# A change to a kernel

A Trainium2 kernel in raw Bass. Each change is traced through the code before it is run; then its result is given, and at the end why.

## The inputs

From the reference program:

~~~python
kernel_name = 'mk_gnn_preln_d1_gnn_r8_7dddfc'
_drawn_inputs = setup_inputs
def setup_inputs(seed: int=0):
    np.random.seed(seed)
    _w = jnp.asarray
    def _rec_inputs():
        import jax
        import jax.numpy as jnp
        _gk = jax.random.key(seed)
        x = -0.0003713 + 1 * jax.random.normal(jax.random.fold_in(_gk, 1), (6250, 256), jnp.float32)
        _s = jax.random.randint(jax.random.fold_in(_gk, 2), (50000,), 0, 6250, jnp.int32)
        _d = jax.random.randint(jax.random.fold_in(_gk, 3), (50000,), 0, 6250, jnp.int32)
        _loop = jnp.arange(6250, dtype=jnp.int32)
        src = jnp.concatenate([_s, _d, _loop])
        dst = jnp.concatenate([_d, _s, _loop])
        _o = jnp.argsort(dst, stable=True)
        src = src[_o]
        dst = dst[_o]
        return (x, src, dst)
    x, src, dst = _rec_inputs()
    def _L0_gnn_setup():
        import jax, jax.numpy as jnp
        import numpy as np
        N, E, D, K, L = (6250, 200000, 256, 4, 2)
        TAU = 1.0
        def _scatter_mean(src, row, num_segments):
            sums = jax.ops.segment_sum(src, row, num_segments=num_segments)
            cnt = jax.ops.segment_sum(jnp.ones((src.shape[0],), dtype=src.dtype), row, num_segments=num_segments)
            return sums / jnp.maximum(cnt, 1.0)[:, None]
        key = jax.random.key(seed)
        k1, k2, k3, k4, k5 = jax.random.split(key, 5)
        x = jax.random.normal(k1, (N, D), dtype=jnp.float32)
        edge_index = jax.random.randint(k2, (2, E), 0, N, dtype=jnp.int64)
        lim_w = float(np.sqrt(6.0 / (2 * D + D)))
        W = jax.random.uniform(k3, (L, K, 2 * D, D), minval=-lim_w, maxval=lim_w, dtype=jnp.float32)
        lim_e = float(np.sqrt(1.0 / D))
        envW = jax.random.uniform(k4, (L, D, K), minval=-lim_e, maxval=lim_e, dtype=jnp.float32)
        envb = jax.random.uniform(k5, (L, K), minval=-lim_e, maxval=lim_e, dtype=jnp.float32)
        return {'x': x, 'edge_index': edge_index, 'W': W, 'envW': envW, 'envb': envb}
    _L0_gnn_all = _L0_gnn_setup()
    _L0_gnn_in = {k: v for k, v in _L0_gnn_all.items() if k in ('W', 'envW', 'envb')}
    del _L0_gnn_all
    return {'x': x, 'src': src, 'dst': dst, 'L0_gnn_W': _L0_gnn_in['W'], 'L0_gnn_envW': _L0_gnn_in['envW'], 'L0_gnn_envb': _L0_gnn_in['envb']}
def setup_inputs(seed=0):
    import zlib
    import numpy as np
    out = dict(_drawn_inputs(seed))
    spreads = {}
    factors = {'L0_gnn_envb': 4.672}
    for name, (base, spread) in spreads.items():
        noise = np.random.default_rng([zlib.crc32(name.encode()), seed]).standard_normal(out[name].shape)
        drawn = base * np.exp(spread * noise) if base else spread * noise
        out[name] = jnp.asarray(drawn.astype(out[name].dtype))
    for name, factor in factors.items():
        out[name] = (out[name] * factor).astype(out[name].dtype)
    return out
~~~

## The kernel

This version passes the check below. Parts that the changes do not touch are left out, as marked.

~~~python
from contextlib import ExitStack
import concourse.bass as bass
from concourse import mybir
P = 128
ALU = mybir.AluOpType
ACT = mybir.ActivationFunctionType
AX = mybir.AxisListType
F32 = mybir.dt.float32
BF16 = mybir.dt.bfloat16
F16 = mybir.dt.float16
F32R = mybir.dt.float32r
I32 = mybir.dt.int32
# ... lines 13 to 17 left out
UT = 2
RU = 12
LOAD = 7
PER_ROUND = 2
WIN = 5
PAIRS_IN = (7, 6)
# ... lines 24 to 26 left out
LO_BITS = 15
HIGH_BITS = -(1 << 12)
STAGE = 4
def gnn_kernel(nc, x, src, dst, W, envW, envb, out):
    N, D = x.shape
    E = src.shape[0]
# ... lines 33 to 35 left out
    NB = -(-N // P)
    TAIL = N - (NB - 1) * P
    R = (NB - 1) // (PER_ROUND + 1)
    SPARSE = R * PER_ROUND + 1
    DENSE = R
    R_ALL = (NB - 1) // PER_ROUND
    assert SPARSE + DENSE == NB and L == 2 and TAIL < P
    assert R_ALL * PER_ROUND + 1 == NB
    U = -(-E // (P * UT * RU)) * RU
    TURNS_ALL = U // RU
    TILES = U * UT
    PAIRS = TILES // 2
    STREAM = (NB - 1) * (U - 1) + U
# ... lines 49 to 51 left out
    XG = -(-NB // LOAD)
    HALF = K * D // 2
    assert PAIRS <= HALF
    WPB = -(-P // WIN)
    WPAIRS = WPB // 2
    WINS = DENSE * WPB
    WC = next(c for c in range(1, 99) if DENSE % c == 0 and WINS // c <= P)
    WP = WINS // WC
    KEYS = NB * WIN
    assert WPB % 2 == 0 and sum(PAIRS_IN) == WPAIRS and len(PAIRS_IN) == PER_ROUND and 2 * KEYS <= 512
    assert WINS <= HALF and E >= P
    DIV = 1024 // WIN + 1
    assert all((b * DIV) >> 10 == b // WIN for b in range(P))
    ROW = 2 * D + 2
# ... lines 66 to 71 left out
    BP = 0
    DM = NB + 1
    RR = DM + R_ALL + 2
    TT = RR + 1
    PN = TT + 1
# ... lines 77 to 81 left out
    def sem(name):
        return ctx.enter_context(nc.semaphore(name))
    def take(eng, s, n=1):
        eng.wait_ge(s, n)
        eng.sem_inc(s, -n)
    with ctx:
        zp_dram = [nc.dram_tensor(f"zp{l}_dram", (NB * P, 2 * D), F32).ap() for l in range(L)]
        a_dram = nc.dram_tensor("a_dram", (DENSE, P, NB * P), U8).ap()
        src_dram = nc.dram_tensor("src_dram", (P, TILES), I32).ap()
        zp = sb("zp", [P, NB, ROW], F32R)
# ... lines 92 to 98 left out
        key_w = sb("key_w", [P, WINS], F16)
        lo_w = sb("lo_w", [P, WINS], F16)
# ... lines 101 to 103 left out
        plan = sb("plan", [1, PN], I32)
# ... lines 105 to 116 left out
        mix = sb("mix", [P, D])
        z_out = sb("z_out", [P, D])
        parts = sb("parts", [P, 2 * D])
        x_in = parts[:, 0:D]
        nodes = sb("nodes", [P, P])
        flag = sb("flag", [1, 4])
        turns_f = sb("turns_f", [1, 4])
        round_no = sb("round_no", [1, R_ALL + 2])
        agg_ps = psum("agg_ps", [P, 2, 512])
        turn_ps = psum("turn_ps", [P, 2, DC, P])
        lg_ps = psum("lg_ps", [P, 512])
        mix_ps = [psum(f"mix{i}_ps", [P, HALF]) for i in range(2)]
        win_ps = [psum(f"win{i}_ps", [P, 512]) for i in range(2)]
# ... lines 130 to 133 left out
        s_w = [sem(f"weights{l}_loaded") for l in range(L)]
        s_x = [sem(f"x{g}_loaded") for g in range(XG)]
        s_pad = sem("pads_written")
# ... lines 137 to 142 stand in the diff
        s_moved = sem("turned_edges_moved")
        s_srcst = sem("turned_src_stored")
        s_cmp = sem("firsts_compared")
# ... lines 146 to 152 left out
        s_wturn = sem("window_edges_turned")
# ... lines 154 to 156 left out
        s_aggr = sem("x_mean_var_ready")
        s_std = sem("x_std_ready")
        s_norm = sem("norm_terms_ready")
# ... lines 160 to 165 stand in the diff
        s_gath = [[sem(f"unit{k}_gathered{l}") for k in range(RU)] for l in range(L)]
        s_idx = [[sem(f"idx_staged{l}_{h}") for h in range(2)] for l in range(L)]
        s_landed = [sem(f"units_landed{l}") for l in range(L)]
        s_free = [sem(f"units_free{l}") for l in range(L)]
        s_ones = sem("ring_ones_written")
# ... lines 171 to 175 left out
        s_win = [sem(f"window_pair{p}_summed") for p in range(2)]
        s_wfree = [sem(f"window_pair{p}_free") for p in range(2)]
# ... lines 178 to 204 left out
        s_zload = [sem(f"z1_parts{g}_loaded") for g in range(XG)]
# ... lines 206 to 214 left out
        with edge_ctx:
# ... lines 216 to 229 left out
            XB = 4
            xs = ed("xs", [P, XB, LOAD, D])
            src_t = ed("src_t", [P, TILES], I32)
            block_end = ed("block_end", [P, NB])
            win_edge = ed("win_edge", [P, DENSE, WPB])
            win_base = parts[:, 0:WINS]
# ... lines 236 to 244 left out
            cf = mean[0:1, 0:NB + 2]
            turn_row = turn_ps[0:1, :, :, :].rearrange("o a c n -> o (a c n)")[:, 0:WINS]
            all_lo = z_out[0:1, P:P + NB]
            lohi = turned_m[0:1, :, 0:NB]
            lohi2 = mix[0:1, 0:2 * NB].rearrange("o (h n) -> o h n", h=2)
            ints = turned_z[0:1, :, 0:NB].bitcast(I32)
# ... lines 251 to 255 left out
            high = [spare[:, i * LOAD * D:(i + 1) * LOAD * D].rearrange("p (t d) -> p t d", d=D) for i in range(2)]
# ... lines 257 to 286 left out
            def xrange(g):
                return g * LOAD, min((g + 1) * LOAD, NB)
            def value(t):
                return rows_of(t // LOAD)[:, t % LOAD, :]
            with nc.Block() as block:
                @block.sync
                def _(sp):
                    def load_x(g):
                        a, b = xrange(g)
                        full = b - 1 if b == NB else b
                        if b == NB:
                            sp.dma_start(rows_of(g)[0:TAIL, b - 1 - a, :], x[(NB - 1) * P:N, :]).then_inc(s_x[g], 16)
                        if full > a:
                            sp.dma_start(rows_of(g)[:, 0:full - a, :], x[a * P:full * P, :].rearrange(
                                "(t p) d -> p t d", p=P)).then_inc(s_x[g], 16)
                    sp.wait_ge(s_pad, 1)
                    load_edges(sp, src_i, src, 0, s_src)
                    for g in range(3):
                        load_x(g)
                    sp.wait_ge(s_pad, 2)
                    load_edges(sp, dst_i, dst, 0, s_dst)
                    sp.wait_ge(s_pad, 3)
                    load_edges(sp, nxt_i, dst, 1, s_nxt)
                    sp.dma_start(envb_sb[0:1, :, :], envb.rearrange("(o l) k -> o l k", o=1)).then_inc(s_env, 16)
                    for l in range(L):
                        with nc.allow_non_contiguous_dma(reason="16-byte rows, once"):
                            sp.dma_start(envw_sb[:, l, :, :], envW[l].rearrange(
                                "(c p) k -> p c k", p=P)).then_inc(s_env, 16)
                    load_x(XB - 1)
                    for g in range(XG):
                        a, b = xrange(g)
# ... lines 318 to 324 stand in the diff
                    sp.dma_start(src_dram, src_t[:]).then_inc(s_srcst, 16)
                @block.gpsimd
                def _(pool):
                    last = CH - 1
                    nc.gpsimd.memset(src_i[:, last, :], 0).then_inc(s_pad, 1)
                    nc.gpsimd.memset(dst_i[:, last, :], NO_NODE).then_inc(s_pad, 1)
                    nc.gpsimd.memset(ident[:], 0.0).then_inc(s_pool0, 1)
# ... lines 332 to 343 left out
                    nc.gpsimd.iota(win_edge[:], pattern=[[P, DENSE], [WIN, WPB]], base=SPARSE * P, channel_multiplier=0,
                                   allow_small_or_imprecise_dtypes=True).then_inc(s_const, 1)
                    count_up(win_base, KEYS, WINS, SPARSE * WPB * KEYS).then_inc(s_const, 1)
                    count_up(all_lo, U - 1, NB, 0).then_inc(s_const, 1)
                    count_up(round_no[:], 1, R_ALL + 2, 0).then_inc(s_const, 1)
                    nc.gpsimd.memset(zp[:, :, 2 * D:].bitcast(F32), 1.0).then_inc(s_const, 1)
                    count_up(key16[:], 1, KEYS, 0).then_inc(s_const, 1)
# ... lines 351 to 361 left out
                def _(dve):
                    def settle(ins):
                        ins.then_inc(s_vec, 1)
                        take(dve, s_vec)
                    def row_stats(g):
                        a, b = xrange(g)
# ... lines 368 to 373 left out
                    def row_norms(g):
                        a, b = xrange(g)
# ... lines 376 to 378 left out
                        nc.vector.scalar_tensor_tensor(out=nbias[:, a:b], in0=mv[:, a:b, 0], scalar=-1.0,
                                                       in1=rstd[:, a:b], op0=ALU.mult,
                                                       op1=ALU.mult).then_inc(s_norm, 1)
                    def take_high(g):
                        a, b = xrange(g)
                        what = rows_of(g)[:, 0:b - a, :]
                        if g >= 2:
                            dve.wait_ge(s_highst, g - 1)
                            dve.wait_ge(s_low, g - 1)
# ... lines 388 to 393 stand in the diff
                        nc.vector.tensor_tensor(zp[:, a:b, D:2 * D], rows_of(g)[:, 0:b - a, :], high[g % 2][:, 0:b - a, :],
                                                ALU.subtract).then_inc(s_low, 1)
                    def compare_firsts():
# ... lines 397 to 400 left out
                        for c in range(CH):
                            for h in range(2):
                                nc.vector.tensor_scalar(compared[:, c, h, :].rearrange("p (a b) -> p a b", b=WPB),
                                                        win_edge[0:PR, :, :],
                                                        dst_f[:, c, h * P:h * P + 1], None,
                                                        ALU.is_gt).then_inc(s_cmp, 1)
                    def window_starts():
                        dve.wait_ge(s_thr, 1)
                        settle(nc.vector.tensor_scalar(start_f[:], win_ps[0][0:WP, 0:WC], -1.0, 0.0, ALU.add, ALU.max))
                        settle(nc.vector.tensor_scalar(start_f[:], start_f[:], float(P), float(E - P), ALU.mult,
                                                       ALU.min))
                        nc.vector.tensor_copy(thr[:], win_ps[1][0:WP, 0:WC])
# ... lines 413 to 422 left out
                    def window_edges():
                        dve.wait_ge(s_winld, 2 * 16 * WC)
                        nc.vector.tensor_copy(win_f[0][:], win_src[:]).then_inc(s_winf, 1)
                        nc.vector.tensor_copy(win_f[1][:], win_dst[:]).then_inc(s_winf, 1)
                    def compare_blocks():
                        for c in range(CH):
                            nc.vector.tensor_scalar(dst_f[:, c, 0:NB], block_end[0:PR, :], dst_f[:, c, 0:1], None,
                                                    ALU.is_gt).then_inc(s_cmp2, 1)
                    def move_turned(i):
                        table, h = (src_t, dst_t)[i // 2], i % 2
                        dve.wait_ge(s_turned, i + 1)
                        to = table[:, 0:TILES].rearrange("p (v h) -> p v h", h=2)[:, :, h]
                        if i < 2:
                            nc.vector.tensor_copy(to, mix_ps[h][:, 0:PAIRS]).then_inc(s_moved, 1)
                        else:
                            nc.vector.tensor_scalar(to, mix_ps[h][:, 0:PAIRS], float(FAR), None,
                                                    ALU.min).then_inc(s_moved, 1)
                    def sum_falls():
                        dve.wait_ge(s_nxt, edge_dmas(1))
                        dve.wait_ge(s_turned, 2)
                        settle(nc.vector.tensor_tensor(fall, dst_i, nxt_i, ALU.is_gt))
                        settle(nc.vector.reduce_sum(falls[:, 0:1], fall, AX.XY))
# ... lines 445 to 475 stand in the diff
                    move_turned(1)
                    dve.wait_ge(s_moved, 2)
                    nc.vector.tensor_copy(gather_idx[:], src_t[:, 0:SLOTS])
                    for g in range(XG):
# ... lines 480 to 485 left out
                        if g == ROWS_AT - 1:
                            compare_firsts()
                        if g == ROWS_AT:
# ... lines 489 to 504 stand in the diff
                    def roots(g):
                        a, b = xrange(g)
                        act.wait_ge(s_aggr, b)
                        nc.scalar.activation(std[:, a:b], mv[:, a:b, 1], ACT.Sqrt, bias=eps[:, 0:1]).then_inc(s_std, 1)
                    def place_high(g):
                        a, b = xrange(g)
                        act.wait_ge(s_high, g + 1)
                        nc.scalar.activation(zp[:, a:b, 0:D], high[g % 2][:, 0:b - a, :], ACT.Copy).then_inc(s_highst, 1)
                    nc.scalar.activation(warm[:], eps[0:1, :], ACT.Sqrt)
                    roots(0)
                    for g in range(XG):
                        a, b = xrange(g)
                        act.wait_ge(s_norm, 2 * g + 2)
# ... lines 518 to 524 stand in the diff
                    place_high(XG - 1)
                @block.tensor
                def _(pe):
                    pe.wait_ge(s_const, CONSTS)
                    def turn_edges(i):
                        edges, h = (src_f, dst_f)[i // 2], i % 2
                        pe.wait_ge((s_srcf, s_dstf)[i // 2], 1)
                        if i >= 2:
                            pe.wait_ge(s_moved, i - 1)
# ... lines 534 to 542 left out
                    for c in range(WC):
                        for i in range(CH):
                            for h in range(2):
                                pe.matmul(win_ps[0][0:WP, c:c + 1], compared[:, i, h, of_block(c)],
# ... lines 547 to 557 left out
                    for i in range(2):
                        pe.wait_ge(s_winf, i + 1)
                        for c in range(WC):
                            mm = pe.transpose(win_ps[i][:, of_block(c)], win_f[i][:, c, :], ident[0:WP, 0:WP])
                    mm.then_inc(s_wturn, 1)
                    counts = lg_ps[0:1, 0:NB + 2]
# ... lines 564 to 569 left out
                    pe.wait_ge(s_moved, 4)
# ... lines 571 to 574 left out
        def mb(name, shape, dt=F32):
            return main_ctx.enter_context(nc.sbuf_tensor(name, shape, dt))
        STRAIGHT, PLACES = 9, 10
        EARLY = 8
        with main_ctx:
            ring = mb("ring", [P, RU, UT, ROW], F32R)
# ... lines 581 to 587 stand in the diff
            def turns_of(eng):
                units = eng.value_load(plan[0:1, TT:TT + 1], min_val=2 * RU, max_val=STREAM + RU - 1)
                return nc.s_assert_within(eng.snap(units // RU), 2, -(-STREAM // RU),
                                          skip_runtime_bounds_check_because="units + RU - 1 over RU")
            def sparse_block(eng, r, i):
                return nc.s_assert_within(eng.snap(r * PER_ROUND + i), 0, NB - 1,
                                          skip_runtime_bounds_check_because="rounds * blocks_per_round < NB")
            def dense_block(eng, dn):
                return eng.snap(dn + SPARSE)
            def table_no(value):
                return nc.s_assert_within(value, 0, DENSE - 1, skip_runtime_bounds_check_because="loaded so")
            def dense_no(eng, r):
                return eng.value_load(plan[0:1, bass.ds(r + DM, 1)], min_val=0, max_val=DENSE - 1)
            def units_of(eng, blk):
                packed = eng.value_load(plan[0:1, bass.ds(blk + BP, 1)], min_val=1 << LO_BITS,
                                        max_val=(STREAM << LO_BITS) + STREAM)
                lo = nc.s_assert_within(eng.snap(packed % (1 << LO_BITS)), 0, STREAM - 1,
                                        skip_runtime_bounds_check_because="packed so")
                hi = nc.s_assert_within(eng.snap(packed >> LO_BITS), 1, STREAM,
                                        skip_runtime_bounds_check_because="packed so")
                return lo, hi
            def unit_no(u):
                return nc.s_assert_within(u, 0, STREAM - 1,
                                          skip_runtime_bounds_check_because="lo <= unit < hi <= stream")
            SPARSE_BANK, DENSE_BANK = 0, 1
            PAIR_FROM = [sum(PAIRS_IN[:g]) for g in range(PER_ROUND + 1)]
            def reload_rows(eng, g):
                a, b = xrange(g)
                eng.dma_start(zp[:, a:b, 0:2 * D].bitcast(F32), zp_dram[1][a * P:b * P, :].rearrange(
                    "(t p) d -> p t d", p=P)).then_inc(s_zload[g], 16)
            with nc.Block() as block:
# ... lines 619 to 625 stand in the diff
                                take(pool, s_idx[l][k // (RU // 2)], 16)
                            take(pool, s_free[l])
                            for t in range(UT):
                                s = k * UT + t
                                pool.indirect_dma_start(
                                    out=ring[:, k, t, 0:2 * D].bitcast(F32), out_offset=None, in_=zp_dram[l],
# ... lines 632 to 643 left out
                def _(sp):
                    for h in range(2):
                        sp.sem_inc(s_idx[0][h], 16)
                    sp.wait_ge(s_srcst, 16)
                    half = SLOTS // 2
                    def load_list(l, h, after):
                        sp.dma_start(gather_idx[:, h * half:(h + 1) * half],
                                     src_dram[:, bass.ds(after * SLOTS + h * half, half)]).then_inc(s_idx[l][h], 16)
                    for k in range(RU):
                        sp.wait_ge(s_gath[0][k], 16 * UT)
                        sp.sem_inc(s_landed[0], 1)
                        if k % (RU // 2) == RU // 2 - 1:
                            load_list(0, k // (RU // 2), 1)
                    sp.wait_ge(s_plan, 1)
                    turns = turns_of(sp)
                    for l in range(L):
                        if l:
                            for h in range(2):
                                take(sp, s_idx[0][h], 16)
                                sp.dma_start(gather_idx[:, h * half:(h + 1) * half],
                                             src_dram[:, h * half:(h + 1) * half]).then_inc(s_idx[l][h], 16)
                            sp.wait_ge(s_zkept, 1)
                            for g in LATER_GROUPS:
                                reload_rows(sp, g)
                            sp.wait_ge(s_z1[1], 1)
                            for g in LAST_GROUPS:
                                reload_rows(sp, g)
                        with sp.Fori(0 if l else 1, turns) as turn:
                            after = sp.snap((turn + 1) % TURNS_ALL)
                            for k in range(RU):
                                sp.wait_ge(s_gath[l][k], turn * (16 * UT) + 16 * UT)
                                sp.sem_inc(s_landed[l], 1)
                                if k % (RU // 2) == RU // 2 - 1:
                                    load_list(l, k // (RU // 2), after)
                    for h in range(2):
                        sp.wait_ge(s_idx[L - 1][h], 16)
                @block.vector
                def _(dve):
# ... lines 682 to 729 stand in the diff
                    settle(nc.vector.tensor_copy(bias[:], mix_ps[0][:, 0:L * K]))
                    dve.wait_ge(s_srcst, 16)
                    dve.sem_inc(s_mixfree[0], 1)
                    dve.sem_inc(s_mixfree[1], 1)
                    dve.sem_inc(s_lgfree, 1)
                    for i in range(2):
                        dve.sem_inc(s_keyfree[i], 1)
                    others_from = dve.alloc_register("others_from")
# ... lines 738 to 741 left out
                    def compare(u, place, units=1):
                        first = dve.snap((u % U) * UT)
                        n = units * UT
                        return nc.vector.tensor_tensor(
                            onehot[:, place:place + units, :, :].rearrange("p u t n -> p (u t) n"),
                            nodes[:].unsqueeze(1).to_broadcast([P, n, P]),
                            dst_t[:, bass.ds(first, n)].unsqueeze(2).to_broadcast([P, n, P]),
# ... lines 749 to 761 left out
                    def look_ahead(blk):
                        lo, hi = units_of(dve, blk)
# ... lines 764 to 800 left out
                    def keep_z(blk):
                        whole = zp[:, bass.ds(blk, 1), :]
                        nc.vector.tensor_tensor(z_in[:], whole[:, :, 0:D].bitcast(F32),
                                                whole[:, :, D:2 * D].bitcast(F32), ALU.add).then_inc(s_zin, 1)
                    def take_mean(l, blk, bank):
# ... lines 806 to 809 left out
                        nc.vector.tensor_scalar(mean[:], agg_ps[:, bank, 0:D], rcnt[:, bass.ds(blk, 1)], None,
                                                ALU.mult).then_inc(s_mean, 1)
                    def take_logits(l):
# ... lines 813 to 815 left out
                        nc.vector.tensor_reduce(negmax[:], logits[:], AX.X, ALU.max, negate=True).then_inc(s_nmax, 1)
                    def take_weights():
                        take(dve, s_ex)
                        settle(nc.vector.reciprocal(rsum[:], ex[:, K:K + 1]))
                        nc.vector.tensor_scalar(wts[:], ex[:], rsum[:, 0:1], None, ALU.mult).then_inc(s_wts, 1)
                    def combine_half(i):
                        take(dve, s_half[i])
                        for k in range(K // 2):
                            ins = nc.vector.scalar_tensor_tensor(
# ... lines 825 to 827 left out
                            if i and k == K // 2 - 1:
                                ins.then_inc(s_over, 1)
# ... lines 830 to 833 left out
                    def result():
# ... lines 835 to 838 left out
                        nc.vector.scalar_tensor_tensor(out=z_out[:], in0=mix[:], scalar=0.0, in1=x_in,
                                                       op0=ALU.max, op1=ALU.add).then_inc(s_res, 1)
                    def split():
# ... lines 842 to 844 left out
                        nc.vector.tensor_tensor(parts[:, D:2 * D], z_out[:], parts[:, 0:D],
                                                ALU.subtract).then_inc(s_lo, 1)
                    def dense_slot(l, r, dn, split_last):
                        following = sparse_block(dve, r, 1)
                        take_logits(l)
                        lo, hi = units_of(dve, following)
# ... lines 851 to 906 left out
                    for l in range(L):
                        first = l == 0
                        zero = dve.snap(rounds * 0)
                        lo, hi = units_of(dve, sparse_block(dve, zero, 0))
# ... lines 911 to 950 left out
                def _(act):
# ... lines 952 to 966 left out
                    def move_pair(g, j):
# ... lines 968 to 975 left out
                        if at + 2 * WIN <= P:
                            nc.scalar.activation(counts_sb[:, :, at:at + 2 * WIN].rearrange(
                                "p c (v n) -> p c v n", n=WIN), two, ACT.Copy).then_inc(s_evac, 1)
# ... lines 979 to 986 left out
                    def store_counts(dn):
                        act.dma_start(a_dram[bass.ds(dn, 1), :, :].rearrange("o p e -> p (o e)"),
                                      counts_sb[:].rearrange("p c n -> p (c n)")).then_inc(s_ast, 16)
# ... lines 990 to 998 left out
                    def fetch_x(blk):
# ... lines 1000 to 1003 left out
                        with act.Else():
                            act.dma_start(parts[0:TAIL, 0:D], x[(NB - 1) * P:N, :]).then_inc(s_xin, 16)
# ... lines 1006 to 1136 left out
                    for l in range(L):
                        first = l == 0
# ... lines 1139 to 1187 left out
                def _(pe):
# ... lines 1189 to 1201 left out
                    def header(blk):
                        lo, hi = units_of(pe, blk)
# ... lines 1204 to 1206 left out
                    def add(l, head, bank, place, at=None, frees="last"):
# ... lines 1208 to 1254 left out
                    def window_pair(j):
                        p = j % 2
                        take(pe, s_wfree[p])
                        if j == 0 or j == 2:
                            take(pe, s_key[j // 2])
                        for v in range(2):
                            mm = pe.matmul(win_ps[p][:, v * KEYS:(v + 1) * KEYS], win_lo[:, 2 * j + v, :],
                                           win_key[:, 2 * j + v, :], start=True, stop=True, skip_group_check=True)
                        mm.then_inc(s_win[p], 1)
# ... lines 1264 to 1408 left out
                    pe.wait_ge(s_ones, 1)
                    for l in range(L):
                        first = l == 0
                        if not first:
# ... lines 1413 to 1415 left out
                        head = header(sparse_block(pe, zero, 0))
                        places(head)
                        logits_of(l)
# ... lines 1419 to 1427 stand in the diff
                                unit(l, head, SPARSE_BANK, i)
# ... lines 1429 to 1439 stand in the diff
                        dense_slot(l, zero, True)
                        with pe.Fori(0, pe.snap(rounds - 1)) as r:
                            next_head = rest_slot(l, r, first)
                            first_slot(l, next_head, first)
# ... lines 1444 to 1470 left out
~~~

## The check

Each version is built for the chip and then run in the instruction-level simulator with its race detector on. The run must end, and the outputs must be finite and agree with the reference within bounds. A version can fail by a data race, a semaphore race, a deadlock, NaN or inf, wrong values, a read of memory that it has not written, or a refusal by the build. The simulator fills memory that was never written with NaN and refuses most reads of bytes that still belong to an earlier tile.

## Change 1, to the kernel above

~~~diff
--- before.py
+++ after.py
@@ -137,6 +137,7 @@
         s_const = sem("constants_ready")
         s_pool0 = sem("gpsimd_prep_step")
         s_vec = sem("vector_step")
+        s_kvec = sem("vector_key_step")
         s_dstf = sem("dst_as_float")
         s_srcf = sem("src_as_float")
         s_turned = sem("edges_turned")
@@ -160,6 +161,7 @@
         s_h = sem("h_ready")
         s_high = sem("h_high_bits_ready")
         s_highst = sem("h_high_part_placed")
+        s_highdve = sem("h_high_part_placed_by_vector")
         s_low = sem("h_low_part_ready")
         s_bias = sem("biases_spread")
         s_hst = [sem(f"h{g}_stored") for g in range(XG)]
@@ -318,7 +320,10 @@
                         sp.wait_ge(s_low, g + 1)
                         if g + XB < XG:
                             load_x(g + XB)
-                        sp.wait_ge(s_highst, g + 1)
+                        if g == XG - 2:
+                            sp.wait_ge(s_highdve, 1)
+                        else:
+                            sp.wait_ge(s_highst, g + 1 if g < XG - 2 else g)
                         sp.dma_start(zp_dram[0][a * P:b * P, :].rearrange("(t p) d -> p t d", p=P),
                                      zp[:, a:b, 0:2 * D].bitcast(F32)).then_inc(s_hst[g], 16)
                     sp.wait_ge(s_moved, 2)
@@ -388,6 +393,9 @@
                         dve.wait_ge(s_h, b)
                         nc.vector.tensor_scalar(high[g % 2][:, 0:b - a, :].bitcast(I32), what.bitcast(I32), HIGH_BITS, None,
                                                 ALU.bitwise_and).then_inc(s_high, 1)
+                    def place_high_here(g):
+                        a, b = xrange(g)
+                        nc.vector.tensor_copy(zp[:, a:b, 0:D], high[g % 2][:, 0:b - a, :]).then_inc(s_highdve, 1)
                     def low_part(g):
                         a, b = xrange(g)
                         dve.wait_ge(s_high, g + 1)
@@ -445,31 +453,6 @@
                         settle(nc.vector.tensor_tensor(fall[:, :, 0:2], dst_i[:, :, 0:2 * P:P],
                                                        nxt_i[:, :, P - 1:2 * P:P], ALU.is_equal))
                         nc.vector.reduce_sum(falls[:, 1:2], fall[:, :, 0:2], AX.XY).then_inc(s_cmp2, 1)
-                    def make_keys():
-                        room = [xs[:, i, :, :].rearrange("p t d -> p (t d)") for i in range(2)]
-                        t_n, t_a, t_b = [room[0][:, i * WINS:(i + 1) * WINS].bitcast(I32) for i in range(3)]
-                        t_c, key = room[1][:, 0:WINS].bitcast(I32), room[1][:, WINS:2 * WINS]
-                        assert 3 * WINS <= LOAD * D
-                        dve.wait_ge(s_low, XG)
-                        dve.wait_ge(s_wturn, 1)
-                        settle(nc.vector.tensor_copy(t_n, win_ps[1][:, 0:WINS]))
-                        nc.vector.tensor_scalar(t_b, t_n, P - 1, None, ALU.bitwise_and)
-                        settle(nc.vector.tensor_scalar(t_a, t_n, 7, None, ALU.logical_shift_right))
-                        settle(nc.vector.tensor_scalar(t_c, t_b, float(DIV), None, ALU.mult))
-                        settle(nc.vector.tensor_scalar(t_c, t_c, 10, None, ALU.logical_shift_right))
-                        settle(nc.vector.scalar_tensor_tensor(out=key, in0=t_c, scalar=float(KEYS - WIN), in1=t_b,
-                                                              op0=ALU.mult, op1=ALU.add))
-                        settle(nc.vector.scalar_tensor_tensor(out=key, in0=t_a, scalar=float(WPB * KEYS), in1=key,
-                                                              op0=ALU.mult, op1=ALU.add))
-                        settle(nc.vector.tensor_copy(t_b, win_ps[0][:, 0:WINS]))
-                        nc.vector.tensor_scalar(t_a, t_b, P - 1, None, ALU.bitwise_and)
-                        settle(nc.vector.tensor_scalar(t_n, t_b, 7, None, ALU.logical_shift_right))
-                        nc.vector.tensor_copy(lo_w[:], t_a)
-                        settle(nc.vector.scalar_tensor_tensor(out=key, in0=t_n, scalar=float(WIN), in1=key,
-                                                              op0=ALU.mult, op1=ALU.add))
-                        settle(nc.vector.tensor_tensor(key, key, win_base, ALU.subtract))
-                        settle(nc.vector.tensor_scalar(key, key, -1.0, float(KEYS), ALU.max, ALU.min))
-                        settle(nc.vector.tensor_copy(key_w[:], key))
                     dve.wait_ge(s_src, edge_dmas(0))
                     nc.vector.tensor_copy(src_f, src_i).then_inc(s_srcf, 1)
                     move_turned(0)
@@ -489,16 +472,16 @@
                             window_starts()
                         if g == EDGES_AT:
                             window_firsts()
+                    place_high_here(XG - 2)
                     take_high(XG - 1)
                     low_part(XG - 1)
-                    window_edges()
                     move_turned(2)
                     move_turned(3)
                     compare_blocks()
                     dve.wait_ge(s_moved, 4)
                     nc.vector.tensor_copy(dst_t[:, TILES:], dst_t[:, 0:UT])
                     sum_falls()
-                    make_keys()
+                    window_edges()
                 @block.scalar
                 def _(act):
                     act.wait_ge(s_const, CONSTS)
@@ -518,7 +501,7 @@
                         for t in range(a, b):
                             nc.scalar.activation(value(t), value(t), ACT.Relu,
                                                  bias=nbias[:, t:t + 1], scale=rstd[:, t:t + 1]).then_inc(s_h, 1)
-                        if g:
+                        if g and g < XG - 1:
                             place_high(g - 1)
                         if g + 1 < XG:
                             roots(g + 1)
@@ -581,7 +564,8 @@
             onehot = mb("onehot", [P, PLACES, UT, P], F32R)
             counts_sb = mb("counts_sb", [P, NB, P], U8)
             win_lo = mb("win_lo", [P, 2 * max(PAIRS_IN), P], BF16)
-            win_key = mb("win_key", [P, 2 * max(PAIRS_IN), KEYS], BF16)
+            win_key_row = mb("win_key", [P, 2 * max(PAIRS_IN) * KEYS], BF16)
+            win_key = win_key_row[:].rearrange("p (v n) -> p v n", n=KEYS)
             stage = mb("stage", [P, 2, STAGE, P], F32R)
             def rounds_of(eng):
                 return eng.value_load(plan[0:1, RR:RR + 1], min_val=R, max_val=R_ALL)
@@ -619,7 +603,6 @@
                 @block.gpsimd
                 def _(pool):
                     pool.wait_ge(s_srcst, 16)
-                    nc.gpsimd.memset(ring[:, :, :, 2 * D:].bitcast(F32), 1.0).then_inc(s_ones, 1)
                     def gather_turn(l):
                         for k in range(RU):
                             if k % (RU // 2) == 0:
@@ -682,48 +665,101 @@
                     def settle(ins):
                         ins.then_inc(s_vec, 1)
                         take(dve, s_vec)
-                    def make_plan():
+                    def settle_key(ins):
+                        ins.then_inc(s_kvec, 1)
+                        take(dve, s_kvec)
+                    def make_plan_and_keys():
                         win_n = win_lo[0:1].rearrange("o v n -> o (v n)")[:, 0:2 * (WINS + 1)].bitcast(F32)
+                        room = win_key_row[:].bitcast(I32)
+                        t_n, t_a, t_b, t_c = [room[:, i * WINS:(i + 1) * WINS] for i in range(4)]
+                        key = counts_sb[:].rearrange("p c n -> p (c n)")[:, 0:4 * WINS].bitcast(F32)
+                        assert 8 * WINS <= 2 * max(PAIRS_IN) * KEYS
                         dve.wait_ge(s_count, 1)
                         nc.vector.memset(win_n[:, WINS:], float(E))
                         nc.vector.tensor_copy(win_n[:, 0:WINS], turn_row)
-                        settle(nc.vector.tensor_copy(cf, lg_ps[0:1, 0:NB + 2]))
+                        nc.vector.tensor_copy(cf, lg_ps[0:1, 0:NB + 2]).then_inc(s_vec, 1)
+                        dve.wait_ge(s_wturn, 1)
+                        nc.vector.tensor_copy(t_n, win_ps[1][:, 0:WINS])
+                        nc.vector.tensor_copy(t_a, win_ps[0][:, 0:WINS]).then_inc(s_kvec, 1)
                         hi = cf[:, 0:NB]
-                        settle(nc.vector.tensor_tensor(win_n[:, 0:WINS], win_n[:, 1:WINS + 1], win_n[:, 0:WINS],
-                                                       ALU.subtract))
-                        settle(nc.vector.tensor_reduce(flag[:, 2:3], win_n[:, 0:WINS], AX.X, ALU.max))
-                        settle(nc.vector.tensor_scalar(flag[:, 2:3], flag[:, 2:3], float(P), None, ALU.is_gt))
-                        settle(nc.vector.tensor_tensor(flag[:, 0:1], cf[:, NB:NB + 1], cf[:, NB + 1:NB + 2], ALU.add))
-                        settle(nc.vector.tensor_tensor(flag[:, 0:1], flag[:, 0:1], flag[:, 2:3], ALU.add))
-                        settle(nc.vector.tensor_scalar(flag[:, 0:1], flag[:, 0:1], 1.0, None, ALU.max))
-                        settle(nc.vector.tensor_scalar(flag[:, 1:2], flag[:, 0:1], -1.0, 1.0, ALU.mult, ALU.add))
+                        take(dve, s_vec)
+                        nc.vector.tensor_tensor(win_n[:, 0:WINS], win_n[:, 1:WINS + 1], win_n[:, 0:WINS],
+                                                ALU.subtract).then_inc(s_vec, 1)
+                        take(dve, s_kvec)
+                        nc.vector.tensor_scalar(t_b, t_n, P - 1, None, ALU.bitwise_and)
+                        nc.vector.tensor_scalar(t_c, t_a, P - 1, None, ALU.bitwise_and)
+                        nc.vector.tensor_scalar(t_n, t_n, 7, None, ALU.logical_shift_right)
+                        nc.vector.tensor_scalar(t_a, t_a, 7, None, ALU.logical_shift_right).then_inc(s_kvec, 1)
+                        take(dve, s_vec)
+                        nc.vector.tensor_reduce(flag[:, 2:3], win_n[:, 0:WINS], AX.X, ALU.max).then_inc(s_vec, 1)
+                        take(dve, s_kvec)
+                        nc.vector.tensor_copy(lo_w[:], t_c).then_inc(s_kvec, 1)
+                        take(dve, s_vec)
+                        nc.vector.tensor_scalar(flag[:, 2:3], flag[:, 2:3], float(P), None, ALU.is_gt).then_inc(s_vec, 1)
+                        take(dve, s_kvec)
+                        nc.vector.tensor_scalar(t_c, t_b, float(DIV), None, ALU.mult).then_inc(s_kvec, 1)
+                        take(dve, s_vec)
+                        nc.vector.tensor_tensor(flag[:, 0:1], cf[:, NB:NB + 1], cf[:, NB + 1:NB + 2],
+                                                ALU.add).then_inc(s_vec, 1)
+                        take(dve, s_kvec)
+                        nc.vector.tensor_scalar(t_c, t_c, 10, None, ALU.logical_shift_right).then_inc(s_kvec, 1)
+                        take(dve, s_vec)
+                        nc.vector.tensor_tensor(flag[:, 0:1], flag[:, 0:1], flag[:, 2:3], ALU.add).then_inc(s_vec, 1)
+                        take(dve, s_kvec)
+                        nc.vector.scalar_tensor_tensor(out=key, in0=t_c, scalar=float(KEYS - WIN), in1=t_b,
+                                                       op0=ALU.mult, op1=ALU.add).then_inc(s_kvec, 1)
+                        take(dve, s_vec)
+                        nc.vector.tensor_scalar(flag[:, 0:1], flag[:, 0:1], 1.0, None, ALU.min).then_inc(s_vec, 1)
+                        take(dve, s_kvec)
+                        nc.vector.scalar_tensor_tensor(out=key, in0=t_n, scalar=float(WPB * KEYS), in1=key,
+                                                       op0=ALU.mult, op1=ALU.add).then_inc(s_kvec, 1)
+                        take(dve, s_vec)
+                        nc.vector.tensor_scalar(flag[:, 1:2], flag[:, 0:1], -1.0, 1.0, ALU.mult,
+                                                ALU.add).then_inc(s_vec, 1)
                         every, some = flag[:, 0:1], flag[:, 1:2]
-                        settle(nc.vector.memset(lohi, 0.0))
-                        settle(nc.vector.tensor_scalar(lohi[:, 1, :], hi, 1.0, None, ALU.max))
-                        settle(nc.vector.tensor_scalar(lohi[:, 0, 1:NB], lohi[:, 1, 0:NB - 1], -1.0, None, ALU.add))
+                        take(dve, s_kvec)
+                        nc.vector.scalar_tensor_tensor(out=key, in0=t_a, scalar=float(WIN), in1=key,
+                                                       op0=ALU.mult, op1=ALU.add).then_inc(s_kvec, 1)
+                        take(dve, s_vec)
+                        nc.vector.memset(lohi, 0.0).then_inc(s_vec, 1)
                         nc.vector.tensor_scalar(lohi2[:, 0, :], all_lo, every, None, ALU.mult)
-                        settle(nc.vector.tensor_scalar(lohi2[:, 1, :], all_lo, float(U), every, ALU.add, ALU.mult))
-                        settle(nc.vector.scalar_tensor_tensor(out=lohi, in0=lohi, scalar=some, in1=lohi2,
-                                                              op0=ALU.mult, op1=ALU.add))
-                        settle(nc.vector.tensor_copy(ints[:, :, 0:NB], lohi))
-                        settle(nc.vector.tensor_scalar(ints[:, 1, 0:NB], ints[:, 1, 0:NB], LO_BITS, None,
-                                                       ALU.logical_shift_left))
-                        settle(nc.vector.tensor_tensor(plan[:, BP:BP + NB], ints[:, 0, 0:NB], ints[:, 1, 0:NB],
-                                                       ALU.bitwise_or))
-                        settle(nc.vector.tensor_scalar(plan[:, DM:DM + R_ALL + 2], round_no[:], float(DENSE - 1), None,
-                                                       ALU.min))
-                        settle(nc.vector.tensor_scalar(turns_f[:, 0:1], every, float(R_ALL - R), float(R), ALU.mult,
-                                                       ALU.add))
-                        settle(nc.vector.tensor_copy(plan[:, RR:RR + 1], turns_f[:, 0:1]))
-                        settle(nc.vector.tensor_scalar(turns_f[:, 1:2], lohi[:, 1, SPARSE - 1:SPARSE], some, None,
-                                                       ALU.mult))
+                        nc.vector.tensor_scalar(lohi2[:, 1, :], all_lo, float(U), every, ALU.add, ALU.mult)
+                        take(dve, s_vec)
+                        nc.vector.tensor_scalar(lohi[:, 1, :], hi, 1.0, None, ALU.max).then_inc(s_vec, 1)
+                        take(dve, s_kvec)
+                        nc.vector.tensor_tensor(key, key, win_base, ALU.subtract).then_inc(s_kvec, 1)
+                        take(dve, s_vec)
+                        nc.vector.tensor_scalar(lohi[:, 0, 1:NB], lohi[:, 1, 0:NB - 1], -1.0, None,
+                                                ALU.add).then_inc(s_vec, 1)
+                        take(dve, s_kvec)
+                        nc.vector.tensor_scalar(key, key, -1.0, float(KEYS), ALU.max, ALU.min).then_inc(s_kvec, 1)
+                        take(dve, s_vec)
+                        nc.vector.scalar_tensor_tensor(out=lohi, in0=lohi, scalar=some, in1=lohi2,
+                                                       op0=ALU.mult, op1=ALU.add).then_inc(s_vec, 1)
+                        take(dve, s_kvec)
+                        nc.vector.tensor_copy(key_w[:], key).then_inc(s_kvec, 1)
+                        nc.vector.tensor_scalar(turns_f[:, 0:1], every, float(R_ALL - R), float(R), ALU.mult, ALU.add)
+                        take(dve, s_vec)
+                        nc.vector.tensor_copy(ints[:, :, 0:NB], lohi).then_inc(s_vec, 1)
+                        nc.vector.tensor_scalar(turns_f[:, 1:2], lohi[:, 1, SPARSE - 1:SPARSE], some, None, ALU.mult)
+                        nc.vector.tensor_scalar(plan[:, DM:DM + R_ALL + 2], round_no[:], float(DENSE - 1), None, ALU.min)
+                        take(dve, s_vec)
+                        nc.vector.tensor_scalar(ints[:, 1, 0:NB], ints[:, 1, 0:NB], LO_BITS, None,
+                                                ALU.logical_shift_left).then_inc(s_vec, 1)
+                        nc.vector.tensor_copy(plan[:, RR:RR + 1], turns_f[:, 0:1])
+                        take(dve, s_vec)
+                        nc.vector.tensor_tensor(plan[:, BP:BP + NB], ints[:, 0, 0:NB], ints[:, 1, 0:NB],
+                                                ALU.bitwise_or).then_inc(s_vec, 1)
+                        take(dve, s_vec)
                         settle(nc.vector.scalar_tensor_tensor(out=turns_f[:, 2:3], in0=lohi[:, 1, NB - 1:NB],
                                                               scalar=every, in1=turns_f[:, 1:2], op0=ALU.mult,
                                                               op1=ALU.add))
                         settle(nc.vector.tensor_scalar(turns_f[:, 3:4], turns_f[:, 2:3], float(RU - 1),
                                                        float(2 * RU), ALU.add, ALU.max))
                         nc.vector.tensor_copy(plan[:, TT:TT + 1], turns_f[:, 3:4]).then_inc(s_plan, 1)
-                    make_plan()
+                        take(dve, s_kvec)
+                    nc.vector.memset(ring[:, :, :, 2 * D:].bitcast(F32), 1.0).then_inc(s_ones, 1)
+                    make_plan_and_keys()
                     dve.wait_ge(s_plan, 1)
                     rounds = rounds_of(dve)
                     dve.wait_ge(s_bias, 1)
@@ -1419,9 +1455,6 @@
                         pe.wait_ge(s_w[l], 16 * CC)
                         product(0)
                         product(1)
-                        if first:
-                            for j in range(PAIRS_IN[0]):
-                                window_pair(j)
                         take(pe, s_landed[l])
                         with pe.If(head["n"] >= STRAIGHT):
                             for i in range(STRAIGHT):
@@ -1429,11 +1462,12 @@
                         with pe.Else():
                             few_units(l, head, SPARSE_BANK)
                         more_units(l, head, SPARSE_BANK)
-                        if first:
-                            for j in range(PAIRS_IN[1]):
-                                window_pair(j)
                         pe.matmul(agg_ps[:, SPARSE_BANK, 2 * P + P:], ident[:], ident[:], start=False, stop=True,
                                   skip_group_check=True).then_inc(s_agg, 1)
+                        if first:
+                            for g in range(PER_ROUND):
+                                for j in range(PAIRS_IN[g]):
+                                    window_pair(j)
                         if not first:
                             for g in range(XG):
                                 pe.wait_ge(s_zload[g], 16)
~~~

### Trace

1. Hunks in order.
 - New semaphores `s_kvec` and `s_highdve`.
 - SP's waits before the `zp_dram[0]` stores change for groups 5 and 6.
 - `place_high_here` is added on Vector; `make_keys` leaves the edge block; `window_edges()` moves after `sum_falls()`.
 - Scalar skips `place_high(XG-2)`.
 - `win_key` becomes a view of a flat row.
 - The ring-ones memset leaves GpSimd and reappears on Vector.
 - `make_plan` becomes `make_plan_and_keys`, with scratch in `win_key_row` and `counts_sb`; one flag clamp changes from max to min.
 - PE's `window_pair` calls all move after `s_agg`.

2. Constants: N=6250, NB=49, R=16, SPARSE=33, DENSE=16, R_ALL=24, XG=7, E=106250, U=420, TILES=840, WPB=26, WINS=416, KEYS=245, WC=4, WP=104.

3. High placement. Scalar places groups 0..4 at loop trips g=1..5, skips at g=6, then places group 6, so `s_highst` ends at 6. SP needs g+1 for g<5, `s_highdve`=1 for g=5, and 6 for g=6: all reachable. `take_high(6)` needs `s_highst`>=5, which group 4 supplies, and group 4 was the last user of `high[0]`. Vector copies `high[1]` for group 5. Is its producer complete? `low_part(5)` waits `s_high`>=6; its call lies in omitted loop lines, but only group 6 is called after the loop. Closed as far as printed.

4. `window_edges` after `sum_falls`: can PE block Vector? Vector's `move_turned(2)` needs `s_turned`>=3, and PE's transposes wait for `s_winf`. The calls of `turn_edges` are in omitted lines. Their inputs need only `s_moved` 1 and 2, met before the row loop. No printed line places them behind the window transposes.

5. Key scratch sizes. `win_key_row` is 14*245=3430 BF16, or 1715 int32; four parts take 1664. The assertion is 3328<=3430. `key` takes 1664 of the 6272 bytes of `counts_sb`. Both fit, and the offsets are multiples of 4. Integer shifts, masks and PSUM-to-SBUF copies on Vector match the operations of the removed `make_keys`.

6. The interleaved chains. The Trainium skill says that the DRAIN after every Vector op does not make a same-engine read after write safe, so each dependency here needs a wait that covers it.
 - First trip: the `cf` copy raises `s_vec`; the `t_n`, `t_a` copies raise `s_kvec`; each is taken before its use.
 - Middle: `lo_w` reads `t_c`, and its increment is taken before `t_c` is overwritten by `t_b*DIV`. `lohi2` has no increment, but later `lohi` operations on the same queue are taken before `lohi2` is read.
 - Last: `key_w`'s increment is taken by the final `take(dve, s_kvec)`; `turns_f[:,0:1]` precedes the `ints` copy, whose increment is taken before `plan[RR]` reads it.
 Every increment has one take; neither semaphore exceeds 1.

7. Lifetime of `win_base` = `parts[:,0:416]`. It is read before `s_plan` rises. Scalar's `fetch_x` also writes `parts`; it sits with the block work, whose round count comes from `plan`. The scratch in `win_key` and `counts_sb` precedes `dve.sem_inc(s_keyfree[i], 1)`, and PE needs `s_key` before writing `win_ps`. Closed.

8. Flag clamp. Old `max(flag,1)` gave `every`>=1 on any input; new `min` gives 0 when all checks are clean, so the dense plan becomes active with rounds 16 instead of 24. A window averages 5*17=85 edges, well under 128, and `dst` is sorted. The formulas for lo, hi and rounds are consistent with `some`=1. This path's remaining code is mostly omitted; no printed fault.

9. `window_pair` order. All 13 pairs now follow `s_agg`. Could key group 1 hold up Vector while PE still needs one-hots? The order of Vector's work at lines 911 to 950 is omitted. The old PE order also had group 1 after `more_units`. No cycle is shown.

10. Ring-ones memset. Old: `pool.wait_ge(s_srcst, 16)` stood directly before the memset on GpSimd. New: Vector's first instruction of the main block is `nc.vector.memset(ring[:, :, :, 2 * D:]...)`, and Vector's own `dve.wait_ge(s_srcst, 16)` comes only after `make_plan_and_keys()`. What does `s_srcst` guard? `sp.dma_start(src_dram, src_t[:]).then_inc(s_srcst, 16)`, the last instruction of SP's edge block, reading `src_t`.

11. Do the bytes meet? `src_t` is an `edge_ctx` tensor; `ring` is allocated first in `main_ctx`, after `edge_ctx` has closed, so that region is available for reuse. `ring` spans 12*2*514*4=49344 bytes per partition. `src_t` (3360 bytes) follows `xs`, which is 4*7*256*4=28672 bytes. If `xs` leads the region, `src_t` is at 28672..32032. The ones of ring row 14 lie at 14*2056+2048=30832..30840, inside it. Ring rows repeat every 2056 bytes, so a 3360-byte tensor anywhere in the ring's span meets a ones column. The tensors before `xs` are at omitted lines; they would need about 20 KB to push `src_t` past the ring.

12. Does anything else order the store before the memset? Vector takes no `s_srcst` count earlier. A block's end orders engine instructions, but SP's store here finishes asynchronously: the Trainium skill on DMA says that completion is known only from the full semaphore count, with a fixed cost near 2 µs. SP itself waits `s_srcst` in the main block, so the store is treated as still in flight there. GpSimd's wait orders GpSimd, not Vector. The DMA read of `src_t` and Vector's write of the ones are therefore unordered.

13. `s_ones` is still reached: Vector raises it and PE waits for 1. GpSimd's gathers touch columns 0:2D only, disjoint from the ones. That part closes.

14. Weighing. The semaphore chains, placements and sizes close. The open fault is the early memset over bytes the `src_t` store may still read. It comes at the start of the main block, before any output, so a race report is the forecast first failure. Doubt remains over the omitted allocation lines, the omitted Vector and Scalar order, and whether the block's end waits for DMAs.

Verdict before the run: it fails with a data race (chance of passing: 37 in 100).

### Result

The version failed with a data race.

~~~text
RaceCondition: Single-core race (core 0)
WRITE(ring) without proper synchronization with prior op READ(src_t) that updates turned_src_stored to 16, but this WRITE only waited on turned_src_stored >= 0. The prior op is SDMA packets on HWDGE queue of SP (qSPDynamicHW) engines 0,1,2,3,4,5,6,7,8,9,10,11,12,13,14,15 (#27 on engine 0).
Prior Instruction I-97 :  SP DMACopy wait:S[turned_edges_moved]>=2 out=[dt.int32@src_dram_set:[[840, 128], [1, 840]]] in=[dt.int32@src_t_set:[[840, 128], [1, 840]]] queue=qSPDynamicHW mode=Copy oob_is_err=True cce_op=AluOpType.bypass single_packet=False ant_dge_precooked=True  update:S[turned_src_stored]+=16
Current Instruction I-1140 : DVE Memset out=[dt.float32@ring_set+512:[[12336, 128], [514, 24], [1, 2]]] mode=Const constant=1065353216  update:S[ring_ones_written]++1
~~~

## Trying a fix

Steps 10 to 12 found this fault: I-97 is the `src_dram` store reading `src_t`, and I-1140 is Vector's memset of `ring`, waiting for `turned_src_stored` >= 0. Vector needs the count of 16 first, which also covers the key scratch written after the memset.

~~~diff
--- before.py
+++ after.py
@@ -759,4 +759,5 @@
                         nc.vector.tensor_copy(plan[:, TT:TT + 1], turns_f[:, 3:4]).then_inc(s_plan, 1)
                         take(dve, s_kvec)
+                    dve.wait_ge(s_srcst, 16)
                     nc.vector.memset(ring[:, :, :, 2 * D:].bitcast(F32), 1.0).then_inc(s_ones, 1)
                     make_plan_and_keys()
~~~

Sixteen is the store's full count, so every read of `src_t` is over before Vector writes a reused byte. The wait takes nothing from `s_srcst`, and SP issued the store in the earlier block, so no cycle arises. The open risk is a fault that the race hid: the interleaved chains, the dense plan under the new clamp, or the later `window_pair` calls against the left-out Vector and Scalar order. That keeps the chance below certainty. Chance of passing: 77 in 100.

The patched version passed the check.

The pass confirms that ordering the store before the memset is enough in the simulator; the patched version was not run on a chip. It cures the fault and keeps the change whole. It gives up the overlap of the `src_t` store with the plan and keys, and leaves Vector's later `s_srcst` wait redundant. Putting the memset after that later wait is another place, not run; the key scratch would then precede the wait.

## Why change 1 failed

The rule follows from the Trainium skill's page on DMA, by which the completion semaphore is the ordering a kernel author has and only its full count means that the data has landed: before an engine's instruction overwrites bytes that a DMA issued by SP is reading, order it after the arrival of the DMA's full semaphore count. Before the change `pool.wait_ge(s_srcst, 16)`, on the same engine as the memset, kept the memset after the store.

On a chip. Without the semaphore wait nothing orders the two, so results could be wrong: a late store could put the bits of 1.0 into the gather indices. Whether the store is in fact late there is not run.

The trace in hindsight. The forecast was right, and steps 10 to 12 decided it. The message confirms the overlap that step 11 could show only on the assumption that less than about 20 KB lies before `xs`; its pattern, 24 rows of stride 514, agrees with the recount of 2056 bytes a row and 49344 in all. It also settles step 14's doubt about the block's end: it does not order the DMA.

Step 4 is false at "need only `s_moved` 1 and 2": `turn_edges(2)` and `turn_edges(3)` also wait for `s_dstf` >= 1.

Steps 3, 4, 7, 8 and 9 rested partly on left-out lines; the patched version's pass settles them for the simulator.

To carry over. When an instruction moves to another engine, list the waits that stood before it on the old engine and check that each one it needs still orders it, by a wait on the new engine or through another engine that has waited, above all a DMA's full count when the written tensor reuses the bytes the DMA reads.
